# A change to a kernel

A Trainium2 kernel in raw Bass. Each change is traced through the code before it is run; then its result is given, and at the end why.

## The inputs

From the reference program:

~~~python
kernel_name = 'mk_adaln_attn_ffn_d1_seqx_r4_7d7228'
~~~

The reference program's inputs, by name, type and shape:

~~~text
x: float32 [4, 512, 256]
cond_512: float32 [4, 128]
L0_cond_down_project: float32 [256, 64]
L0_cond_down_gamma: float32 [128, 64]
L0_cond_down_beta: float32 [128, 64]
L0_cond_up_project: float32 [64, 256]
L0_cond_up_gamma: float32 [128, 256]
L0_cond_up_beta: float32 [128, 256]
L0_attn_Wp: float32 [256, 40]
L0_attn_bp: float32 [40]
L0_attn_Wv: float32 [256, 256]
L0_attn_Wo: float32 [256, 256]
L0_cond2_W_dec: float32 [128, 7710]
L0_cond2_b_dec: float32 [7710]
L0_cond2_V: float32 [30, 256]
L0_ffn_gate_w: float32 [8, 256]
L0_ffn_expert_w: float32 [8, 256, 256]
~~~

## The kernel

This version passes the check below.

~~~python
from contextlib import ExitStack
import concourse.bass as bass
from concourse import mybir
F32 = mybir.dt.float32
F16 = mybir.dt.float16
ALU = mybir.AluOpType
ACT = mybir.ActivationFunctionType
AX_X = mybir.AxisListType.X
P = 128
B, T, D = 4, 512, 256
TT = T // P
DC = D // P
HD = 64
H, DEPTH = 8, 5
DH = D // H
NF = 2 ** DEPTH
HG = 4
NG = H // HG
K = 30
KP = 32
E = 8
CW = 2 * P
U_COLS = D * K // 4
U_PIECE = U_COLS // 4
UNITS = [(g, *u) for chunk in (((0, 0, 256, True, False), (1, 128, 128, True, True)),
                               ((0, 256, 256, False, False), (1, 256, 256, False, False), (2, 256, 256, True, False),
                                (3, 384, 128, True, True))) for g in range(NG) for u in chunk]
BU = len(UNITS)
ALL = B * BU
BC = 2 * NG
RING = 4
LONG = 4
def unit(u):
    return u // BU, UNITS[u % BU]
def diagonals(u):
    return sum(unit(i)[1][4] for i in range(u + 1))
def chunks(u):
    return sum(unit(i)[1][5] for i in range(u + 1))
def place(u):
    first = u
    while first % BU and not unit(first - 1)[1][5]:
        first -= 1
    return chunks(u) - unit(u)[1][5], u - first
def long(m):
    return m % BC >= NG
def longs(m):
    return sum(long(i) for i in range(m + 1))
def adds(u):
    return sum(long(place(i)[0]) and place(i)[1] > 0 for i in range(min(u + 1, ALL)))
ALL_T, FIRST, SECOND = (0, 1, 2, 3), (0, 1), (2, 3)
PROLOGUE = [("cond",), ("xT", 0, 0), ("xT", 0, 1), ("gdn", (0,)), ("gup", 0), ("down", 0), ("gup", 1), ("up", 0, 0),
            ("up", 0, 1),
            ("VL", 0, 0), ("VL", 0, 1), ("VL", 0, 2), ("VL", 0, 3), ("feat", 0), ("xT", 1, 0), ("xT", 1, 1),
            ("gup", 2), ("gdn", (1, 2, 3)), ("phi", 0, 0), ("phi", 0, 1), ("down", 1), ("gup", 3), ("up", 1, 0),
            ("up", 1, 1), ("VL", 1, 0), ("U", 0), ("VL", 1, 1), ("U", 1), ("wT",), ("VL", 1, 2), ("U", 2), ("woT",),
            ("VL", 1, 3), ("U", 3), ("Q",), ("feat", 1), ("eT", 0), ("eT", 1), ("start",)]
def between(b):
    n1, n2, prv = b + 1, b + 2, b - 1
    gaps = [[] for _ in range(BU)]
    if n2 < B:
        gaps[0] += [("xT", n2, 0)]
        gaps[1] += [("xT", n2, 1)]
    if n1 < B:
        gaps[0] += [("phi", n1, 0)]
        gaps[1] += [("phi", n1, 1)]
    if b == 0:
        gaps[0] += [("eT", 4)]
        gaps[1] += [("G", 0)]
        gaps[2] += [("ubT",)]
        gaps[3] += [("eT", 5)]
        gaps[5] += [("eT", 6), ("Uadd",)]
        gaps[6] += [("WoU",), ("eT", 7)]
        gaps[9] += [("G", 1)]
    if prv >= 1:
        gaps[0] += [("out", prv - 1, 3)]
    if prv >= 0:
        gaps[2] += [("zT", prv, ALL_T)]
        gaps[3] += [("zs", prv, ALL_T)]
        gaps[4] += [("zo", prv, 0)]
        gaps[5] += [("zo", prv, 1)]
    if n2 < B:
        gaps[3] += [("down", n2)]
        gaps[4] += [("up", n2, 0)]
        gaps[5] += [("up", n2, 1)]
        gaps[6] += [("VL", n2, 0)]
        gaps[8] += [("VL", n2, 1)]
        gaps[10] += [("VL", n2, 2), ("VL", n2, 3)]
        gaps[11] += [("feat", n2)]
    if prv >= 0:
        gaps[6] += [("zoT", prv, 0)]
        gaps[7] += [("out", prv, 0), ("zoT", prv, 1)]
        gaps[9] += [("out", prv, 1)]
        gaps[11 if n2 < B else 10] += [("out", prv, 2)]
    if b == B - 1:
        gaps[7] += [("zT", b, FIRST)]
        gaps[8] += [("zs", b, FIRST), ("zo", b, 0)]
        gaps[11] += [("out", prv, 3), ("zoT", b, 0)]
    return gaps
ORDER = PROLOGUE + [("eT", 2), ("eT", 3)]
_open = []
for _b in range(B):
    for _i, _gap in enumerate(between(_b)):
        _u = _b * BU + _i
        ORDER += [("unit", _u)] + _open
        _m = place(_u)[0]
        _open = [("den", _m)] if UNITS[_i][5] and long(_m) else []
        ORDER += _gap
ORDER += _open + [("out", B - 1, 0), ("zT", B - 1, SECOND), ("zs", B - 1, SECOND), ("zo", B - 1, 1),
                  ("out", B - 1, 1), ("zoT", B - 1, 1), ("out", B - 1, 2), ("out", B - 1, 3)]
NO_BANK = ("unit", "den", "start", "Uadd", "feat", "zo")
EARLY = 6
WORK, _turns = {}, [0] * EARLY
for _n, _s in enumerate(s for s in ORDER if s[0] not in NO_BANK):
    _k = _n % (EARLY if _s in PROLOGUE else 2)
    WORK[_s] = (_n, _k, _turns[_k])
    _turns[_k] += 1
EARLY_TURNS = [1 + max(turn for _, k, turn in WORK.values() if k == i) for i in range(EARLY)]
def build(nc, x, cond, down_project, down_gamma, down_beta, up_project, up_gamma, up_beta, Wp, bp, Wv, Wo,
          W_dec, b_dec, V, gate_w, expert_w, out):
    with ExitStack() as ctx:
        def sb(name, shape, dt=F32):
            return ctx.enter_context(nc.sbuf_tensor(name, shape, dt))
        def ps(name, shape, dt=F32):
            return ctx.enter_context(nc.psum_tensor(name, shape, dt))
        def sem(name):
            return ctx.enter_context(nc.semaphore(name))
        x_nat = sb("x_nat", [P, B, TT, D])
        cond_nat = sb("cond_nat", [B, P])
        gam_dn = sb("gam_dn", [P, 2 * HD])
        gam_up = sb("gam_up", [P, 2 * D])
        dproj = sb("dproj", [P, DC, HD])
        uproj = sb("uproj", [P, D])
        w_vl = sb("w_vl", [P, DC, D + H * DEPTH])
        bp_b = sb("bp_b", [P, H * DEPTH])
        wo = sb("wo", [P, DC, D])
        wdec = sb("wdec", [P, (D + 1) * K])
        bdec = sb("bdec", [P, DC, K])
        bdec_row = sb("bdec_row", [B, K])
        v4 = sb("v4", [P, D])
        gate = sb("gate", [E, D])
        ex_nat = sb("ex_nat", [P, E, DC, D])
        ident = sb("ident", [P, P])
        level = sb("level", [P, HG, NF])
        level_d = sb("level_d", [P, HG * NF])
        rootc = sb("rootc", [P, 1])
        ones = sb("ones", [P, DH])
        rank8 = sb("rank8", [P, TT, E])
        cond_b = sb("cond_b", [P, B, P])
        cond_c = sb("cond_c", [P, KP])
        w_dn = sb("w_dn", [P, B, DC, HD])
        w_up = sb("w_up", [P, B, D])
        u_row = sb("u_row", [P, U_COLS + K])
        u_raw = sb("u_raw", [P, DC, B, K])
        u_w = sb("u_w", [P, DC, B, KP])
        ub_row = sb("ub_row", [B, TT, KP])
        ub_col = sb("ub_col", [P, B])
        wt = sb("wt", [P, DC * P + DC * E])
        wo_t = sb("wo_t", [P, DC, D])
        wo_u = sb("wo_u", [P, DC, B * KP])
        q_bd = sb("q_bd", [P, TT, E])
        ex_t = wdec[:, 0:E * DC * D].rearrange("p (e c f) -> p e c f", e=E, c=DC)
        tiles = wdec[:, E * DC * D:E * DC * D + 2 * HG * CW].rearrange("p (i h q) -> p i h q", i=2, h=HG)
        gexp = sb("gexp", [P, 2, D])
        x_t = sb("x_t", [P, B, DC, T])
        act_t = sb("act_t", [P, T // 2])
        h_t = sb("h_t", [P, DC, T])
        v_two = sb("v_two", [P, 2, TT, D])
        v_sb = [v_two[:, 0], v_two[:, 1], ex_nat[:, 0:2].rearrange("p e c d -> p (e c) d")]
        logit = sb("logit", [P, TT, H * DEPTH])
        sign = sb("sign", [P, TT * H, DEPTH])
        feat = sb("feat", [P, TT * H, NF])
        feat_h = sb("feat_h", [P, NG, 5 * T], F16)
        st = sb("st", [P, 2, NG, HG, 2 * T], F16)
        prob = sb("prob", [P, RING, HG, CW])
        rden = sb("rden", [P, CW])
        ctx_t = sb("ctx_t", [P, 2, NG, T])
        z_t = sb("z_t", [P, P])
        z_nat = sb("z_nat", [P, TT, KP])
        smax = sb("smax", [P, TT])
        kmax = sb("kmax", [P, TT])
        hit = sb("hit", [P, TT, E])
        key = sb("key", [P, TT, E])
        pick = sb("pick", [P, TT, E])
        zo = sb("zo", [P, TT, E, KP])
        zo_t = wdec[:, E * DC * D + 2 * HG * CW:E * DC * D + 2 * HG * CW + 2 * T].rearrange("p (c t) -> p c t", c=2)
        u_dram = nc.dram_tensor("u_scratch", (B, D * K), F32, kind="Internal").ap()
        s_ps = ps("s_ps", [P, 2, HG, CW])
        c_ps = [ps(f"c_ps{i}", [P, 2 * CW]) for i in range(2)]
        work = [ps(f"work{i}", [P, T]) for i in range(2)]
        work += [s_ps[:, i // 2, 2 * (i % 2):2 * (i % 2) + 2, :].rearrange("p h q -> p (h q)") for i in range(4)]
        ld_cond, ld_gdn, ld_gup, ld_dp, ld_up, ld_vl, ld_bp = [sem("ld_" + n) for n in
                                                             ("cond", "gdn", "gup", "dp", "up", "vl", "bp")]
        ld_wo, ld_wdec, ld_bdec, ld_v, ld_gate, ld_ex = [sem("ld_" + n) for n in
                                                         ("wo", "wdec", "bdec", "v", "gate", "ex")]
        ld_x = [sem(f"ld_x{b}") for b in range(B)]
        v_zero = sem("v_zero")
        ident_ready = sem("ident_ready")
        consts = sem("consts")
        rootc_ready = sem("rootc_ready")
        cond_ready = sem("cond_ready")
        wdn_ready = sem("wdn_ready")
        wup_ready = sem("wup_ready")
        filled = sem("filled")
        emptied = [sem(f"emptied{i}") for i in range(EARLY)]
        logit_ready = sem("logit_ready")
        sign_ready = sem("sign_ready")
        feat_ready = sem("feat_ready")
        stacked = [sem(f"stacked{b}") for b in range(B)]
        high_ready = sem("high_ready")
        copies_ready = sem("copies_ready")
        halves_ready = sem("halves_ready")
        scored = sem("scored")
        exped = sem("exped")
        masked = sem("masked")
        summed = sem("summed")
        added = sem("added")
        closed = sem("closed")
        ctx_ready = sem("ctx_ready")
        u_rows = sem("u_rows")
        u_stored = sem("u_stored")
        u_moved = sem("u_moved")
        u_ready = sem("u_ready")
        zo_ready = sem("zo_ready")
        chain_v = sem("chain_v")
        chain_p = sem("chain_p")
        stored = sem("stored")
        def full(eng, step):
            eng.wait_ge(filled, WORK[step][0] + 1)
        def done(eng, step):
            eng.wait_ge(emptied[WORK[step][1]], WORK[step][2] + 1)
        def bank(step):
            return work[WORK[step][1]]
        def empty(step):
            return emptied[WORK[step][1]]
        block = ctx.enter_context(nc.Block())
        @block.sync
        def _(sp):
            sp.dma_start(cond_nat[:], cond).then_inc(ld_cond, 16)
            sp.dma_start(x_nat[:, 0], x[0].rearrange("(t p) d -> p t d", p=P)).then_inc(ld_x[0], 16)
            sp.dma_start(gam_dn[:, 0:HD], down_gamma).then_inc(ld_gdn, 16)
            sp.dma_start(gam_dn[:, HD:2 * HD], down_beta).then_inc(ld_gdn, 16)
            sp.dma_start(w_vl[:, :, 0:D], Wv.rearrange("(c p) n -> p c n", p=P)).then_inc(ld_vl, 16)
            sp.dma_start(w_vl[:, :, D:], Wp.rearrange("(c p) n -> p c n", p=P)).then_inc(ld_vl, 16)
            sp.dma_start(x_nat[:, 1], x[1].rearrange("(t p) d -> p t d", p=P)).then_inc(ld_x[1], 16)
            sp.dma_start(wdec[:], W_dec).then_inc(ld_wdec, 16)
            sp.dma_start(ex_nat[:], expert_w.rearrange("e (c p) h -> p e c h", p=P)).then_inc(ld_ex, 16)
            for s in ORDER:
                if s[0] == "phi" and s[2] == NG - 1:
                    b = s[1]
                    sp.wait_ge(copies_ready, NG * (b + 1))
                    sp.wait_ge(halves_ready, NG * (b + 1))
                    if b >= 2:
                        sp.wait_ge(scored, BU * (b - 1))
                    for q, pair in enumerate((0, 1, 3, 2)):
                        for h in range(HG):
                            sp.dma_start(st[NF * q:NF * (q + 1), b % 2, :, h, :],
                                         feat_h[NF * h:NF * (h + 1), :, T * pair:T * (pair + 2)]
                                         ).then_inc(stacked[b], 16)
                    if b + 2 < B:
                        sp.dma_start(x_nat[:, b + 2], x[b + 2].rearrange("(t p) d -> p t d", p=P)
                                     ).then_inc(ld_x[b + 2], 16)
                elif s == ("U", 3):
                    done(sp, s)
                    for j in range(4):
                        sp.dma_start(u_dram[:, U_COLS * j:U_COLS * (j + 1)], u_row[KP * j:KP * j + B, 0:U_COLS]
                                     ).then_inc(u_stored, 16)
                    sp.wait_ge(u_stored, 16 * 4)
                    for c in range(DC):
                        sp.dma_start(u_raw[:, c], u_dram[:, P * K * c:P * K * (c + 1)].rearrange(
                            "b (p k) -> p b k", k=K)).then_inc(u_moved, 16)
                elif s[0] == "out":
                    _, b, t = s
                    done(sp, s)
                    sp.dma_start(out[b, P * t:P * (t + 1), :], x_nat[:, b, t, :]).then_inc(stored, 16)
            sp.wait_ge(stored, 16 * TT * B)
        @block.gpsimd
        def _(pool):
            nc.gpsimd.memset(ident[:], 0.0).then_inc(chain_p, 1)
            pool.wait_ge(chain_p, 1)
            nc.gpsimd.affine_select(out=ident[:], in_=ident[:], compare_op=ALU.not_equal, fill=1.0, base=0,
                                    pattern=[[-1, P]], channel_multiplier=1).then_inc(ident_ready, 1)
            nc.gpsimd.memset(v4[:], 0.0).then_inc(v_zero, 1)
            for m in range(DEPTH + 1):
                lo, hi = (0, 1) if m == 0 else (2 ** (m - 1), 2 ** m)
                c = (2.0 ** (1 - max(m, 1)) - 2.0 ** -DEPTH) / DEPTH
                nc.gpsimd.memset(level[:, :, lo:hi], c ** 0.5)
            for e in range(E):
                nc.gpsimd.memset(rank8[:, :, e:e + 1], float(E - e))
            nc.gpsimd.memset(feat[:, :, 0:1], 1.0)
            nc.gpsimd.memset(ones[:], 1.0)
            nc.gpsimd.memset(q_bd[:], 0.0)
            nc.gpsimd.memset(u_w[:], 0.0)
            nc.gpsimd.memset(ub_row[:], 0.0).then_inc(consts, 1)
            pool.wait_ge(v_zero, 1)
            pool.dma_start(bp_b[:], bp.rearrange("(a n) -> a n", a=1).broadcast_to([P, H * DEPTH])
                           ).then_inc(ld_bp, 16)
            pool.dma_start(wo[:], Wo.rearrange("(c p) n -> p c n", p=P)).then_inc(ld_wo, 16)
            for j in range(4):
                pool.dma_start(v4[KP * j:KP * j + K, :], V).then_inc(ld_v, 16)
            pool.dma_start(gate[:], gate_w).then_inc(ld_gate, 16)
            pool.dma_start(bdec[:], b_dec[0:D * K].rearrange("(c p k) -> p c k", p=P, k=K)).then_inc(ld_bdec, 16)
            pool.dma_start(bdec_row[:], b_dec[D * K:].rearrange("(a k) -> a k", a=1).broadcast_to([B, K])
                           ).then_inc(ld_bdec, 16)
            for s in ORDER:
                if s == ("start",) or s[0] == "unit":
                    for u in (0, 1) if s == ("start",) else (s[1] + 2,):
                        if u < ALL and unit(u)[1][4]:
                            pool.wait_ge(exped, u + 1)
                            tri = prob[:, u % RING, :, 0:P]
                            nc.gpsimd.affine_select(out=tri, in_=tri, compare_op=ALU.is_ge, fill=0.0, base=0,
                                                    pattern=[[0, HG], [1, P]], channel_multiplier=-1
                                                    ).then_inc(masked, 1)
                elif s[0] == "zo":
                    _, b, hf = s
                    done(pool, ("zs", b, ALL_T if b < B - 1 else SECOND if hf else FIRST))
                    for t in (2 * hf, 2 * hf + 1):
                        ins = nc.gpsimd.tensor_tensor(zo[:, t], z_nat[:, t:t + 1, :].broadcast_to([P, E, KP]),
                                                      pick[:, t, :].unsqueeze(2).broadcast_to([P, E, KP]), ALU.mult)
                    ins.then_inc(zo_ready, 1)
        @block.scalar
        def _(act):
            act.dma_start(gam_up[:, 0:D], up_gamma).then_inc(ld_gup, 16)
            act.dma_start(gam_up[:, D:2 * D], up_beta).then_inc(ld_gup, 16)
            act.dma_start(dproj[:], down_project.rearrange("(c p) n -> p c n", p=P)).then_inc(ld_dp, 16)
            act.dma_start(uproj[0:HD, :], up_project).then_inc(ld_up, 16)
            act.dma_start(uproj[HD:2 * HD, :], up_project).then_inc(ld_up, 16)
            for s in ORDER:
                if s == ("start",) or s[0] == "unit":
                    for u in (0, 1) if s == ("start",) else (s[1] + 2,):
                        if u < ALL:
                            n = unit(u)[1][3]
                            act.wait_ge(scored, u + 1)
                            if u >= RING:
                                act.wait_ge(summed, u - RING + 1)
                                if adds(u - RING + 1):
                                    act.wait_ge(added, adds(u - RING + (place(u - RING)[1] == 0)))
                            nc.scalar.activation(prob[:, u % RING, :, 0:n], s_ps[:, u % 2, :, 0:n],
                                                 ACT.Exp).then_inc(exped, 1)
                elif s[0] == "xT" and s[1] > 0:
                    full(act, s)
                    nc.scalar.copy(x_t[:, s[1], s[2], :], bank(s)[:]).then_inc(empty(s), 1)
                elif s[0] == "down":
                    full(act, s)
                    nc.scalar.activation(act_t[:], bank(s)[:, 0:T // 2], ACT.Relu).then_inc(empty(s), 1)
                elif s[0] == "VL":
                    _, b, t = s
                    full(act, s)
                    act.wait_ge(logit_ready, TT * b + t + 1)
                    nc.scalar.copy(v_sb[b % 3][:, t, :], bank(s)[:, 0:D]).then_inc(empty(s), 1)
                    if t == TT - 1:
                        if b >= 1:
                            act.wait_ge(feat_ready, b)
                        nc.scalar.activation(sign[:], logit[:].rearrange("p t (h l) -> p (t h) l", l=DEPTH),
                                             ACT.Tanh, scale=0.5).then_inc(sign_ready, 1)
                elif s[0] == "phi":
                    _, b, g = s
                    slots = feat_h[:, g, :].rearrange("p (n t) -> p n t", t=T)
                    if b == 0 and g == 0:
                        act.wait_ge(rootc_ready, 1)
                    full(act, s)
                    if b >= 1:
                        act.wait_ge(stacked[b - 1], 16 * 4 * HG)
                    nc.scalar.activation(slots[:, 0, :], bank(s)[:], ACT.Copy, scale=rootc[:]).then_inc(high_ready, 1)
                    act.wait_ge(high_ready, NG * b + g + 1)
                    nc.scalar.copy(slots[:, 1, :], slots[:, 0, :])
                    nc.scalar.copy(slots[:, 4, :], slots[:, 0, :]).then_inc(copies_ready, 1)
                elif s[0] == "wT":
                    full(act, s)
                    nc.scalar.copy(wt[:], bank(s)[:, 0:DC * (P + E)]).then_inc(empty(s), 1)
                elif s[0] == "woT":
                    full(act, s)
                    nc.scalar.copy(wo_t[:].rearrange("p c n -> p (c n)"), bank(s)[:]).then_inc(empty(s), 1)
                elif s[0] == "eT":
                    full(act, s)
                    nc.scalar.copy(ex_t[:, s[1]].rearrange("p c n -> p (c n)"), bank(s)[:]).then_inc(empty(s), 1)
                elif s[0] == "zT":
                    _, b, ts = s
                    rows = slice(KP * ts[0], KP * (ts[-1] + 1))
                    if b == 0:
                        done(act, ("ubT",))
                    full(act, s)
                    nc.scalar.activation(z_t[rows, :], bank(s)[rows, 0:P], ACT.Identity, bias=ub_col[rows, b:b + 1]
                                         ).then_inc(empty(s), 1)
                elif s[0] == "zoT":
                    full(act, s)
                    nc.scalar.copy(zo_t[:, :, CW * s[2]:CW * (s[2] + 1)], bank(s)[:].rearrange("p (e t) -> p e t", e=2)
                                   ).then_inc(empty(s), 1)
        @block.vector
        def _(dve):
            links = [0]
            def link(ins):
                links[0] += 1
                ins.then_inc(chain_v, 1)
                dve.wait_ge(chain_v, links[0])
            def normalise(m):
                b, g, half = m // BC, m % NG, m % BC // NG
                if m >= 1:
                    dve.wait_ge(ctx_ready, m)
                link(nc.vector.reciprocal(rden[:], c_ps[m % 2][:, CW:2 * CW]))
                nc.vector.tensor_tensor(ctx_t[:, b % 2, g, CW * half:CW * (half + 1)], c_ps[m % 2][:, 0:CW], rden[:],
                                        ALU.mult).then_inc(ctx_ready, 1)
            dve.wait_ge(consts, 1)
            dve.wait_ge(ident_ready, 1)
            link(nc.vector.tensor_tensor(level_d[:], level[:].rearrange("p h f -> p (h f)"), ident[:], ALU.mult))
            nc.vector.reduce_sum(rootc[:], level_d[:], AX_X).then_inc(rootc_ready, 1)
            nc.vector.memset(cond_c[:], 0.0)
            for s in ORDER:
                kind = s[0]
                if kind == "cond":
                    full(dve, s)
                    link(nc.vector.tensor_copy(cond_b[:], bank(s)[:, 0:B].unsqueeze(2).broadcast_to([P, B, P])))
                    nc.vector.tensor_copy(cond_c[:, 0:B], bank(s)[:, 0:B]).then_inc(empty(s), 1)
                elif kind == "xT" and s[1] == 0:
                    full(dve, s)
                    nc.vector.tensor_copy(x_t[:, 0, s[2], :], bank(s)[:]).then_inc(empty(s), 1)
                elif kind == "gdn":
                    g = bank(s)[:].rearrange("p (b n) -> p b n", b=B)
                    dve.wait_ge(ld_dp, 16)
                    full(dve, s)
                    for b in s[1]:
                        ins = nc.vector.tensor_tensor(w_dn[:, b], dproj[:],
                                                      g[:, b:b + 1, 0:HD].broadcast_to([P, DC, HD]), ALU.mult)
                    link(ins)
                    for b in s[1]:
                        ins = nc.vector.tensor_tensor(w_dn[:, b], w_dn[:, b],
                                                      g[:, b:b + 1, HD:2 * HD].broadcast_to([P, DC, HD]), ALU.add)
                    ins.then_inc(empty(s), 1)
                elif kind == "gup":
                    b = s[1]
                    dve.wait_ge(ld_up, 32)
                    full(dve, s)
                    link(nc.vector.tensor_tensor(w_up[:, b, :], uproj[:], bank(s)[:, 0:D], ALU.mult))
                    nc.vector.tensor_tensor(w_up[:, b, :], w_up[:, b, :], bank(s)[:, D:2 * D], ALU.add
                                            ).then_inc(empty(s), 1)
                elif kind == "up":
                    _, b, j = s
                    full(dve, s)
                    half = slice(T // 2 * j, T // 2 * (j + 1))
                    nc.vector.tensor_tensor(h_t[:, :, half], bank(s)[:].rearrange("p (c t) -> p c t", c=DC),
                                            x_t[:, b, :, half], ALU.add).then_inc(empty(s), 1)
                elif kind == "VL":
                    _, b, t = s
                    if t == 0:
                        dve.wait_ge(ld_bp, 16)
                        if b >= 1:
                            dve.wait_ge(sign_ready, b)
                    full(dve, s)
                    nc.vector.tensor_tensor(logit[:, t, :], bank(s)[:, D:D + H * DEPTH], bp_b[:], ALU.add
                                            ).then_inc(logit_ready, 1)
                elif kind == "phi":
                    _, b, g = s
                    slots = feat_h[:, g, :].rearrange("p (n t) -> p n t", t=T)
                    dve.wait_ge(high_ready, NG * b + g + 1)
                    nc.vector.scalar_tensor_tensor(out=slots[:, 2, :], in0=bank(s)[:], scalar=rootc[:],
                                                   in1=slots[:, 0, :], op0=ALU.mult, op1=ALU.subtract
                                                   ).then_inc(empty(s), 1)
                    done(dve, s)
                    nc.vector.tensor_copy(slots[:, 3, :], slots[:, 2, :]).then_inc(halves_ready, 1)
                elif kind == "Q":
                    full(dve, s)
                    for j in range(TT):
                        ins = nc.vector.tensor_copy(q_bd[KP * j:KP * j + KP, j, :], bank(s)[KP * j:KP * j + KP, 0:E])
                    ins.then_inc(empty(s), 1)
                elif kind == "U":
                    m = s[1]
                    if m == 3:
                        dve.wait_ge(ld_bdec, 32)
                        full(dve, s)
                        nc.vector.tensor_tensor(ub_row[:, :, 0:K],
                                                bank(s)[0:B, U_PIECE:U_PIECE + K].unsqueeze(1).broadcast_to([B, TT, K]),
                                                bdec_row[:].unsqueeze(1).broadcast_to([B, TT, K]), ALU.add)
                    full(dve, s)
                    nc.vector.tensor_copy(u_row[:, U_PIECE * m:U_PIECE * (m + 1)], bank(s)[:, 0:U_PIECE]
                                          ).then_inc(empty(s), 1)
                elif kind == "ubT":
                    full(dve, s)
                    nc.vector.tensor_copy(ub_col[:], bank(s)[:, 0:B]).then_inc(empty(s), 1)
                elif kind == "Uadd":
                    dve.wait_ge(u_moved, 16 * DC)
                    for c in range(DC):
                        ins = nc.vector.tensor_tensor(u_w[:, c, :, 0:K], u_raw[:, c],
                                                      bdec[:, c:c + 1, :].broadcast_to([P, B, K]), ALU.add)
                    ins.then_inc(u_ready, 1)
                elif kind == "WoU":
                    full(dve, s)
                    nc.vector.tensor_copy(wo_u[:].rearrange("p c n -> p (c n)"), bank(s)[:, 0:DC * P]
                                          ).then_inc(empty(s), 1)
                elif kind == "G":
                    full(dve, s)
                    nc.vector.tensor_tensor(gexp[:, s[1], :], bank(s)[:, 0:D], v4[:], ALU.add
                                            ).then_inc(empty(s), 1)
                elif kind == "start":
                    pass
                elif kind == "unit":
                    u = s[1]
                    m, i = place(u)
                    if not long(m) and unit(u)[1][5]:
                        dve.wait_ge(summed, u + 1)
                        normalise(m)
                    v = u + 1
                    if v < ALL and long(place(v)[0]) and place(v)[1] > 0:
                        m, i = place(v)
                        _, (_, _, _, n, diagonal, _) = unit(v)
                        dve.wait_ge(exped, v + 1)
                        if diagonal:
                            dve.wait_ge(masked, diagonals(v))
                        if i > 1:
                            dve.wait_ge(added, adds(v) - 1)
                        acc = tiles[:, m % 2, :, CW - n:CW]
                        other = prob[:, (v - 1) % RING, :, 0:n] if i == 1 else acc
                        nc.vector.tensor_tensor(acc, other, prob[:, v % RING, :, 0:n], ALU.add).then_inc(added, 1)
                elif kind == "den":
                    dve.wait_ge(closed, longs(s[1]))
                    normalise(s[1])
                elif kind == "zs":
                    _, b, ts = s
                    nt = len(ts)
                    span = slice(ts[0], ts[-1] + 1)
                    sc = bank(s)[:, P:P + nt * E].rearrange("p (t e) -> p t e", e=E)
                    full(dve, s)
                    if b >= 1:
                        dve.wait_ge(zo_ready, 2 * b)
                    nc.vector.tensor_copy(z_nat[:, span, :].rearrange("p t k -> p (t k)"), bank(s)[:, 0:KP * nt])
                    link(nc.vector.reduce_max(smax[:, span], sc, AX_X))
                    link(nc.vector.tensor_tensor(hit[:, span], sc,
                                                 smax[:, span].unsqueeze(2).broadcast_to([P, nt, E]), ALU.is_ge))
                    link(nc.vector.tensor_tensor(key[:, span], hit[:, span], rank8[:, span], ALU.mult))
                    link(nc.vector.reduce_max(kmax[:, span], key[:, span], AX_X))
                    nc.vector.tensor_tensor(pick[:, span], key[:, span],
                                            kmax[:, span].unsqueeze(2).broadcast_to([P, nt, E]),
                                            ALU.is_equal).then_inc(empty(s), 1)
                elif kind == "out":
                    _, b, t = s
                    full(dve, s)
                    nc.vector.tensor_tensor(x_nat[:, b, t, :], bank(s)[:, 0:D], x_nat[:, b, t, :], ALU.add
                                            ).then_inc(empty(s), 1)
                elif kind == "feat":
                    b = s[1]
                    dve.wait_ge(sign_ready, b + 1)
                    if b >= 1:
                        full(dve, ("phi", b - 1, NG - 1))
                    link(nc.vector.tensor_copy(feat[:, :, 1:2], sign[:, :, 0:1]))
                    for i in range(1, DEPTH):
                        n = 2 ** i
                        ins = nc.vector.tensor_tensor(feat[:, :, n:2 * n], feat[:, :, 0:n],
                                                      sign[:, :, i:i + 1].broadcast_to([P, TT * H, n]), ALU.mult)
                        if i < DEPTH - 1:
                            link(ins)
                    ins.then_inc(feat_ready, 1)
        @block.tensor
        def _(pe):
            def mm(o, w, r, start=True, stop=True):
                return nc.tensor.matmul(o, w, r, start=start, stop=stop, skip_group_check=True)
            def scores(u):
                b, (g, kt, q0, n, _, _) = unit(u)
                if u % BU == 0:
                    pe.wait_ge(stacked[b], 16 * 4 * HG)
                if u >= 2:
                    pe.wait_ge(exped, u - 1)
                else:
                    for k in (2 + 2 * u, 3 + 2 * u):
                        pe.wait_ge(emptied[k], EARLY_TURNS[k])
                for h in range(HG):
                    ins = mm(s_ps[:, u % 2, h, 0:n],
                             st[:, b % 2, g, h, P * kt:P * (kt + 1)], st[:, b % 2, g, h, T + q0:T + q0 + n])
                ins.then_inc(scored, 1)
            def context(u):
                b, (g, kt, q0, n, diagonal, last) = unit(u)
                m, _ = place(u)
                if diagonal:
                    pe.wait_ge(masked, diagonals(u))
                pe.wait_ge(exped, u + 1)
                if kt == 0:
                    if m >= 2:
                        pe.wait_ge(ctx_ready, m - 1)
                    if u % BU == 0:
                        done(pe, ("VL", b, TT - 1))
                lo = q0 % CW
                for h in range(HG):
                    ins = mm(c_ps[m % 2][DH * h:DH * (h + 1), lo:lo + n],
                             v_sb[b % 3][:, kt, DH * (HG * g + h):DH * (HG * g + h + 1)], prob[:, u % RING, h, 0:n],
                             start=(kt == 0), stop=last)
                if not long(m):
                    for h in range(HG):
                        ins = mm(c_ps[m % 2][DH * h:DH * (h + 1), CW + lo:CW + lo + n], ones[:],
                                 prob[:, u % RING, h, 0:n], start=False, stop=last)
                ins.then_inc(summed, 1)
            def denominators(m):
                pe.wait_ge(added, (LONG - 1) * longs(m))
                for h in range(HG):
                    ins = mm(c_ps[m % 2][DH * h:DH * (h + 1), CW:2 * CW], ones[:], tiles[:, m % 2, h, :], start=False)
                ins.then_inc(closed, 1)
            pe.wait_ge(ident_ready, 1)
            for s in ORDER:
                kind = s[0]
                if kind == "start":
                    pe.wait_ge(consts, 1)
                    scores(0)
                    scores(1)
                    continue
                if kind == "unit":
                    context(s[1])
                    if s[1] + 2 < ALL:
                        scores(s[1] + 2)
                    continue
                if kind == "den":
                    denominators(s[1])
                    continue
                if kind in NO_BANK:
                    continue
                _, k, turn = WORK[s]
                o = bank(s)
                if turn:
                    pe.wait_ge(emptied[k], turn)
                if kind == "cond":
                    pe.wait_ge(ld_cond, 16)
                    ins = nc.tensor.transpose(o[:, 0:B], cond_nat[:], ident[0:B, 0:B])
                elif kind == "gdn":
                    done(pe, ("cond",))
                    pe.wait_ge(ld_gdn, 32)
                    for b in s[1]:
                        ins = mm(o[:, P * b:P * (b + 1)], cond_b[:, b, :], gam_dn[:])
                elif kind == "gup":
                    if s[1] == 0:
                        pe.wait_ge(ld_gup, 32)
                    ins = mm(o[:], cond_b[:, s[1], :], gam_up[:])
                elif kind == "xT":
                    _, b, c = s
                    if c == 0:
                        pe.wait_ge(ld_x[b], 16)
                    for t in range(TT):
                        ins = nc.tensor.transpose(o[:, P * t:P * (t + 1)], x_nat[:, b, t, P * c:P * (c + 1)], ident[:])
                elif kind == "down":
                    b = s[1]
                    if b <= 1:
                        done(pe, ("gdn", (0,) if b == 0 else (1, 2, 3)))
                    for c in range(DC):
                        done(pe, ("xT", b, c))
                    for c in range(DC):
                        for j in range(2):
                            ins = mm(o[HD * j:HD * (j + 1), 0:T // 2], w_dn[:, b, c, :],
                                     x_t[:, b, c, T // 2 * j:T // 2 * (j + 1)], start=(c == 0), stop=(c == DC - 1))
                elif kind == "up":
                    _, b, j = s
                    if j == 0:
                        done(pe, ("gup", b))
                        done(pe, ("down", b))
                    for c in range(DC):
                        ins = mm(o[:, T // 2 * c:T // 2 * (c + 1)], w_up[HD * j:HD * (j + 1), b, P * c:P * (c + 1)],
                                 act_t[HD * j:HD * (j + 1), :])
                elif kind == "VL":
                    _, b, t = s
                    if t == 0:
                        if b == 0:
                            pe.wait_ge(ld_vl, 32)
                        done(pe, ("up", b, 0))
                        done(pe, ("up", b, 1))
                    for c in range(DC):
                        ins = mm(o[:, 0:D + H * DEPTH], h_t[:, c, P * t:P * (t + 1)], w_vl[:, c, :],
                                 start=(c == 0), stop=(c == DC - 1))
                elif kind == "phi":
                    _, b, g = s
                    pe.wait_ge(feat_ready, b + 1)
                    for t in range(TT):
                        ins = nc.tensor.transpose(
                            o[:, P * t:P * (t + 1)],
                            feat[:, H * t + HG * g:H * t + HG * (g + 1), :].rearrange("p h f -> p (h f)"), ident[:])
                elif kind == "wT":
                    pe.wait_ge(ld_v, 16 * 4)
                    pe.wait_ge(ld_gate, 16)
                    for c in range(DC):
                        nc.tensor.transpose(o[:, P * c:P * (c + 1)], v4[:, P * c:P * (c + 1)], ident[:])
                        ins = nc.tensor.transpose(o[:, DC * P + E * c:DC * P + E * (c + 1)],
                                                  gate[:, P * c:P * (c + 1)], ident[0:E, 0:E])
                elif kind == "woT":
                    pe.wait_ge(ld_wo, 16)
                    for d in range(DC):
                        for c in range(DC):
                            ins = nc.tensor.transpose(o[:, D * d + P * c:D * d + P * (c + 1)],
                                                      wo[:, c, P * d:P * (d + 1)], ident[:])
                elif kind == "Q":
                    done(pe, ("wT",))
                    for c in range(DC):
                        ins = mm(o[:, 0:E], wt[:, P * c:P * (c + 1)], wt[:, DC * P + E * c:DC * P + E * (c + 1)],
                                 start=(c == 0), stop=(c == DC - 1))
                elif kind == "U":
                    m = s[1]
                    if m == 0:
                        pe.wait_ge(ld_wdec, 16)
                    for j in range(4):
                        lo = U_COLS * j + U_PIECE * m
                        ins = mm(o[KP * j:KP * (j + 1), 0:U_PIECE], cond_c[:], wdec[:, lo:lo + U_PIECE])
                    if m == 3:
                        ins = mm(o[0:KP, U_PIECE:U_PIECE + K], cond_c[:], wdec[:, D * K:(D + 1) * K])
                elif kind == "ubT":
                    done(pe, ("U", 3))
                    ins = nc.tensor.transpose(o[:, 0:B], ub_row[:].rearrange("b j k -> b (j k)"), ident[0:B, 0:B])
                elif kind == "WoU":
                    pe.wait_ge(u_ready, 1)
                    done(pe, ("woT",))
                    for c in range(DC):
                        for d in range(DC):
                            ins = mm(o[:, P * c:P * (c + 1)], wo_t[:, d, P * c:P * (c + 1)],
                                     u_w[:, d].rearrange("p b k -> p (b k)"), start=(d == 0), stop=(d == DC - 1))
                elif kind == "eT":
                    e = s[1]
                    if e == 0:
                        pe.wait_ge(ld_ex, 16)
                    for hc in range(DC):
                        for fc in range(DC):
                            ins = nc.tensor.transpose(o[:, D * hc + P * fc:D * hc + P * (fc + 1)],
                                                      ex_nat[:, e, fc, P * hc:P * (hc + 1)], ident[:])
                elif kind == "G":
                    for e in range(4):
                        done(pe, ("eT", 4 * s[1] + e))
                    for hc in range(DC):
                        for j in range(4):
                            ins = mm(o[KP * j:KP * (j + 1), 0:D], wt[:, P * hc:P * hc + KP],
                                     ex_t[:, 4 * s[1] + j, hc, :], start=(hc == 0), stop=(hc == DC - 1))
                elif kind == "zT":
                    _, b, ts = s
                    if b == 0:
                        done(pe, ("ubT",))
                        done(pe, ("WoU",))
                    pe.wait_ge(ctx_ready, BC * b + (NG if ts == FIRST else BC))
                    for c in range(2 * DC):
                        for t in ts:
                            tok = slice(P * t, P * (t + 1))
                            w = u_w[:, c, b, :] if c < DC else wo_u[:, c - DC, KP * b:KP * (b + 1)]
                            r = x_t[:, b, c, tok] if c < DC else ctx_t[:, b % 2, c - DC, tok]
                            ins = mm(o[KP * t:KP * (t + 1), 0:P], w, r, start=(c == 0), stop=(c == 2 * DC - 1))
                elif kind == "zs":
                    _, b, ts = s
                    done(pe, ("zT", b, ts))
                    if b == 0:
                        done(pe, ("Q",))
                    rows = slice(KP * ts[0], KP * (ts[-1] + 1))
                    nc.tensor.transpose(o[:, 0:KP * len(ts)], z_t[rows, :], ident[rows, rows])
                    ins = mm(o[:, P:P + len(ts) * E], z_t[rows, :],
                             q_bd[rows, ts[0]:ts[-1] + 1].rearrange("p t e -> p (t e)"))
                elif kind == "zoT":
                    _, b, hf = s
                    pe.wait_ge(zo_ready, 2 * b + hf + 1)
                    for e in range(2):
                        for i in range(2):
                            ins = nc.tensor.transpose(
                                o[:, CW * e + P * i:CW * e + P * (i + 1)],
                                zo[:, 2 * hf + i, 4 * e:4 * e + 4, :].rearrange("p e k -> p (e k)"), ident[:])
                elif kind == "out":
                    _, b, t = s
                    if b == 0 and t == 0:
                        done(pe, ("G", 0))
                        done(pe, ("G", 1))
                    tok = slice(P * t, P * (t + 1))
                    for c in range(2 * DC):
                        if c == DC:
                            done(pe, ("zoT", b, t // 2))
                        w = ctx_t[:, b % 2, c, tok] if c < DC else zo_t[:, c - DC, tok]
                        r = wo[:, c, :] if c < DC else gexp[:, c - DC, :]
                        ins = mm(o[:, 0:D], w, r, start=(c == 0), stop=(c == 2 * DC - 1))
                ins.then_inc(filled, 1)
NAMES = ["x", "cond_512", "L0_cond_down_project", "L0_cond_down_gamma", "L0_cond_down_beta", "L0_cond_up_project",
         "L0_cond_up_gamma", "L0_cond_up_beta", "L0_attn_Wp", "L0_attn_bp", "L0_attn_Wv", "L0_attn_Wo",
         "L0_cond2_W_dec", "L0_cond2_b_dec", "L0_cond2_V", "L0_ffn_gate_w", "L0_ffn_expert_w"]
def kernel(**inputs):
    import numpy as np
    import concourse.bacc as bacc
    from concourse.bass_utils import run_bass_kernel_spmd as run
    nc = bacc.Bacc("TRN2", target_bir_lowering=False, num_devices=1)
    arrays, args = {}, []
    for name in NAMES:
        a = np.ascontiguousarray(inputs[name])
        arrays["in_" + name] = a
        args.append(nc.dram_tensor("in_" + name, a.shape, mybir.dt.from_np(a.dtype), kind="ExternalInput").ap())
    args.append(nc.dram_tensor("out_x", (B, T, D), F32, kind="ExternalOutput").ap())
    build(nc, *args)
    return run(nc, [arrays], core_ids=[0]).results[0]["out_x"]
~~~

## The check

Each version is built for the chip and then run in the instruction-level simulator with its race detector on. The run must end, and the outputs must be finite and agree with the reference within bounds. A version can fail by a data race, a semaphore race, a deadlock, NaN or inf, wrong values, a read of memory that it has not written, or a refusal by the build. The simulator fills memory that was never written with NaN and refuses most reads of bytes that still belong to an earlier tile. The race detector takes semaphore waits and drains, with what follows from them, as order. Queue order serves between TensorE's matmuls and transposes, except in the row-tile case below; on another engine it does not order a compute instruction's write after an earlier compute instruction's read, whatever the distance. It also counts as data races, when nothing orders them, two engines on one PSUM bank and 32-partition quadrant, reads included; two matmuls from different row tiles of one tiling mode into one bank and quadrant; and two Pool instructions in which different Q7 cores both read or both write the same 16 partitions, the cores being counted from each operand's start partition. A wait on an engine's compute instruction covers its earlier compute instructions. Most reads of SBUF or PSUM bytes last written under another tensor's name are refused, padding included.

## Change 1, to the kernel above

~~~diff
--- before.py
+++ after.py
@@ -101,12 +101,18 @@
 for _b in range(B):
     for _i, _gap in enumerate(between(_b)):
         _u = _b * BU + _i
-        ORDER += [("unit", _u)] + _open
+        if _u % 2:
+            ORDER += _open
+            _open = []
+        ORDER += [("unit", _u)] + _gap
         _m = place(_u)[0]
-        _open = [("den", _m)] if UNITS[_i][5] and long(_m) else []
-        ORDER += _gap
+        if UNITS[_i][5] and long(_m):
+            _open = [("den", _m)]
 ORDER += _open + [("out", B - 1, 0), ("zT", B - 1, SECOND), ("zs", B - 1, SECOND), ("zo", B - 1, 1),
                   ("out", B - 1, 1), ("zoT", B - 1, 1), ("out", B - 1, 2), ("out", B - 1, 3)]
+def pair(step):
+    first = 0 if step == ("start",) else step[1] + 1
+    return [u for u in (first, first + 1) if first % 2 == 0 and u < ALL]
 NO_BANK = ("unit", "den", "start", "Uadd", "feat", "zo")
 EARLY = 6
 WORK, _turns = {}, [0] * EARLY
@@ -303,7 +309,7 @@
                            ).then_inc(ld_bdec, 16)
             for s in ORDER:
                 if s == ("start",) or s[0] == "unit":
-                    for u in (0, 1) if s == ("start",) else (s[1] + 2,):
+                    for u in pair(s):
                         if u < ALL and unit(u)[1][4]:
                             pool.wait_ge(exped, u + 1)
                             tri = prob[:, u % RING, :, 0:P]
@@ -326,7 +332,7 @@
             act.dma_start(uproj[HD:2 * HD, :], up_project).then_inc(ld_up, 16)
             for s in ORDER:
                 if s == ("start",) or s[0] == "unit":
-                    for u in (0, 1) if s == ("start",) else (s[1] + 2,):
+                    for u in pair(s):
                         if u < ALL:
                             n = unit(u)[1][3]
                             act.wait_ge(scored, u + 1)
@@ -492,23 +498,23 @@
                 elif kind == "start":
                     pass
                 elif kind == "unit":
-                    u = s[1]
-                    m, i = place(u)
-                    if not long(m) and unit(u)[1][5]:
-                        dve.wait_ge(summed, u + 1)
-                        normalise(m)
-                    v = u + 1
-                    if v < ALL and long(place(v)[0]) and place(v)[1] > 0:
-                        m, i = place(v)
-                        _, (_, _, _, n, diagonal, _) = unit(v)
-                        dve.wait_ge(exped, v + 1)
-                        if diagonal:
-                            dve.wait_ge(masked, diagonals(v))
-                        if i > 1:
-                            dve.wait_ge(added, adds(v) - 1)
-                        acc = tiles[:, m % 2, :, CW - n:CW]
-                        other = prob[:, (v - 1) % RING, :, 0:n] if i == 1 else acc
-                        nc.vector.tensor_tensor(acc, other, prob[:, v % RING, :, 0:n], ALU.add).then_inc(added, 1)
+                    for u in (s[1] - 1, s[1]) if s[1] % 2 else ():
+                        m, i = place(u)
+                        if not long(m) and unit(u)[1][5]:
+                            dve.wait_ge(summed, u + 1)
+                            normalise(m)
+                    for v in pair(s):
+                        if long(place(v)[0]) and place(v)[1] > 0:
+                            m, i = place(v)
+                            _, (_, _, _, n, diagonal, _) = unit(v)
+                            dve.wait_ge(exped, v + 1)
+                            if diagonal:
+                                dve.wait_ge(masked, diagonals(v))
+                            if i > 1:
+                                dve.wait_ge(added, adds(v) - 1)
+                            acc = tiles[:, m % 2, :, CW - n:CW]
+                            other = prob[:, (v - 1) % RING, :, 0:n] if i == 1 else acc
+                            nc.vector.tensor_tensor(acc, other, prob[:, v % RING, :, 0:n], ALU.add).then_inc(added, 1)
                 elif kind == "den":
                     dve.wait_ge(closed, longs(s[1]))
                     normalise(s[1])
@@ -599,9 +605,11 @@
                     scores(1)
                     continue
                 if kind == "unit":
-                    context(s[1])
-                    if s[1] + 2 < ALL:
-                        scores(s[1] + 2)
+                    if s[1] % 2:
+                        context(s[1] - 1)
+                        context(s[1])
+                    for u in pair(s):
+                        scores(u)
                     continue
                 if kind == "den":
                     denominators(s[1])
~~~

### Trace

1. The hunks in order.
   - ORDER loop: `den` steps are now flushed before the next odd unit, and a step's gap follows its unit directly.
   - `pair(step)`: new helper returning units first and first+1 when `first` is even.
   - Pool: the masks on `prob` follow `pair`.
   - Scalar: the exps from `s_ps` into `prob` follow `pair`.
   - Vector: odd steps normalise for units s-1 and s (`c_ps`, `rden`, `ctx_t`), then add for s+1 and s+2 into `tiles` (`added`).
   - Tensor: odd steps run context(s-1), context(s), then scores(s+1), scores(s+2).

2. Constants. UNITS holds chunks of 2, 2, 4 and 4 units, so BU=12, ALL=48, BC=4. Chunks begin at 0, 2, 4, 8, all even, and 12 is even, so a pair never straddles a chunk or a batch. m=2 is units 4-7 and m=3 is units 8-11; both are long. Diagonals are 1, 3, 6, 7, 10, 11.

3. Does `pair` cover each unit once? `start` gives 0,1; unit 1 gives 2,3; unit 23 gives 24,25; unit 45 gives 46,47; unit 47 has first=48 and gives none. Even units have an odd `first` and give none. Every engine uses the same list. The Sync loop has a local `pair` in `for q, pair in enumerate(...)`, but that belongs to another function, which never calls the helper. Name and coverage are sound.

4. Do the work banks move? `unit` and `den` are in NO_BANK, and the gaps keep their relative order, so WORK's index, bank and turn are the same. `emptied` and `filled` values stand.

5. Scores against exp on `s_ps`. At step 1 scores(2) waits `exped` >= 1 and scores(3) waits >= 2; `start` on Scalar supplies both. At step s, scores(s+2) waits `exped` >= s+1, supplied at step s-2. The wait also shows that exp(u-2) has finished reading the two banks of `s_ps[:, u % 2]`. exp(u) waits `scored` u+1. There is no bank conflict, and the dependency goes backwards only.

6. Is a ring slot of `prob` overwritten early? Exp(8) needs `summed` >= 5 (context(4), Tensor step 5) and `added` >= adds(5)=1 (add 5, now at Vector step 3); it runs at step 7. Exp(9) needs `summed` 6 and `added` 1. Exp(10) needs adds(6)=2 and exp(11) adds(7)=3, both from step 5. Exp(12), overwriting unit 8 with i=0, needs adds(9)=4, from step 7. Unit 4's second reader, add 5, is covered by `place(u - RING)[1] == 0`. Exp(6) and exp(7) find adds(3)=adds(4)=0; units 2 and 3 have no add, so context alone matters. Masks on the old slot precede `summed` because context waits `masked`.

7. Could Vector and Scalar block each other? Vector step s waits `exped` up to s+3 from Scalar step s. Scalar step s waits adds up to s-1, issued at Vector step s-2, and contexts up to s-1, issued at Tensor step s. Tensor step s waits for exps and masks from step s-2 or earlier. Masks at Pool step s wait only for exps. No cycle arises inside a step.

8. Context and `ctx_ready`. Context(4), m=2, needs 1: normalise(0), step 1. Context(8), m=3, needs 2: normalise(1), step 3. Context(12), m=4, at step 13 needs 3: normalise(2), at `den` 2 before unit 9. Context(14), m=5, at step 15 needs 4: normalise(3), at `den` 3 before unit 13. Context(16) needs 5: normalise(4), step 13. Vector's sequence stays 0, 1, 2, 3, 4, as `dve.wait_ge(ctx_ready, m)` requires. At the tail, `den` 15 is flushed after unit 47 and before `zT` SECOND, which needs 16.

9. Does the delayed `den` spoil a PSUM bank? Den(2) writes `c_ps[0]` columns 256-511 with start=False. Context(4) opened the bank with start=True, clearing the bits of each quadrant's whole bank, as the Trainium skill's PSUM page has it, so the first write there overwrites. Between context(7) and `den` 2 nothing opens `c_ps[0]`: context(8) follows den and uses `c_ps[1]`. For m=3, context(12) on `c_ps[0]` follows den(3) on Tensor. Short chunks normalise after `summed` u+1 of their last unit, while the pair's contexts use that same chunk and the next writer of that bank waits `ctx_ready`. Vector reads never meet Tensor writes in one bank.

10. `tiles` reuse. Adds 5, 6, 7 fill `tiles[0]`, and den(2) waits `added` >= 3. Den(3) waits 6, supplied by adds 9 at step 7 and 10, 11 at step 9. Could add 17 (m=6, `tiles[0]`, Vector step 15) overtake den(2)'s read? Vector's own `dve.wait_ge(closed, longs(s[1]))` at `den` 2 came earlier and closes it. Back-to-back adds 6 and 7 read and write `acc`; `dve.wait_ge(added, adds(v) - 1)` orders them. The first write of `tiles` over `wdec` is one step earlier, at step 3, yet the U matmuls reading `wdec` were passed by `full(dve, s)` in the prologue.

11. Do gaps now run too early? `zT` of the previous batch is in gap 2; its `ctx_ready` 4(b+1) comes from `den` before unit 12b'+1 of the next batch b'. For b=3, `zT` FIRST in gap 7 needs 14, given at step 39. Gap 8's `zs` FIRST uses only that. All inputs are issued earlier.

12. `v_sb` reuse. VL(b+2) begins in gap 6 of batch b and replaces batch b-1's values; its last contexts run at step 12b-1, and the Scalar copy waits `filled` of a later matmul. That orders it. Context(12b) still waits VL(b,3).

13. `ctx_t` reuse. Out(b-2,3) in gap 0 of batch b reads tokens 384-511 of `ctx_t[b%2]`. Normalise for batch b starts at step 12b+1, after Vector's `full` for that `out`. Den(3) of b-1, now after gap 0, writes the other parity. No overlap.

14. `st` reuse. Phi(b,1)'s copies wait `scored` >= 12(b-1), whose last unit 12(b-1)-1 is scored by step 12(b-1)-3, before that gap. Scores(12b), at step 12b-1, waits `stacked[b]`, started in gap 1 of batch b-1. No deadlock and no early overwrite.

15. Weighing. No race, cycle or changed value turns up. The riskiest move is the delayed `den` across the batch boundary beside context(12) and context(14); `pe.wait_ge(ctx_ready, m - 1)` closes it, with `closed` protecting `tiles`. The forecast is a pass.

Verdict before the run: it passes the check (chance of passing: 93 in 100).

### Result

The version passed the check. It also gave the right result on a Trainium2 chip.

## Why change 1 passed

A near version deadlocked:

~~~text
DeadlockException: Deadlock detected!
simulate(): machine quiescent with 35 timeline(s) still parked — deadlock:
  core 0 I-1317: parked on SemWait { wait: SyncWait { sync_type: semaphore, id: 125, ant_name: Some("emptied0"), wait_mode: sem_ge_imm, wait_value: Some(8), wait_reg: None }, receive_overhead_ns: 29 }
  core 0 I-220: parked on SemWait { wait: SyncWait { sync_type: semaphore, id: 142, ant_name: Some("exped"), wait_mode: sem_ge_imm, wait_value: Some(3), wait_reg: None }, receive_overhead_ns: 35 }
[cut]
~~~

From that version to this one (the hunks that bear on the fault; one other is left out):

~~~diff
--- before.py
+++ after.py
@@ -111,4 +111,7 @@
 ORDER += _open + [("out", B - 1, 0), ("zT", B - 1, SECOND), ("zs", B - 1, SECOND), ("zo", B - 1, 1),
                   ("out", B - 1, 1), ("zoT", B - 1, 1), ("out", B - 1, 2), ("out", B - 1, 3)]
+def pair(step):
+    first = 0 if step == ("start",) else step[1] + 1
+    return [u for u in (first, first + 1) if first % 2 == 0 and u < ALL]
 NO_BANK = ("unit", "den", "start", "Uadd", "feat", "zo")
 EARLY = 6
@@ -307,5 +310,5 @@
             for s in ORDER:
                 if s == ("start",) or s[0] == "unit":
-                    for u in (0, 1) if s == ("start",) else (s[1] + 2,):
+                    for u in pair(s):
                         if u < ALL and unit(u)[1][4]:
                             pool.wait_ge(exped, u + 1)
@@ -330,5 +333,5 @@
             for s in ORDER:
                 if s == ("start",) or s[0] == "unit":
-                    for u in (0, 1) if s == ("start",) else (s[1] + 2,):
+                    for u in pair(s):
                         if u < ALL:
                             n = unit(u)[1][3]
@@ -606,7 +609,6 @@
                         context(s[1] - 1)
                         context(s[1])
-                        for u in (s[1] + 1, s[1] + 2):
-                            if u < ALL:
-                                scores(u)
+                    for u in pair(s):
+                        scores(u)
                     continue
                 if kind == "den":
~~~

The easiest place to break was the gap between an even unit and the next odd one. Tensor now issues scores(2) and scores(3) only at unit 1, yet gap 0 still holds `("xT", 2, 0)`, `("phi", 1, 0)` and `("eT", 4)`. `for u in pair(s):` on Scalar and Tensor keeps this right: `pair(("unit", 0))` is empty, so Scalar reaches the gap copies without waiting for scores(2).

The near version kept `(s[1] + 2,)` on Scalar. At unit 0 it waited for `scored` 3, which Tensor could give only after gap 0. Counting WORK turns, xT(2,0) is bank 0 turn 7 and eT(4) is bank 0 turn 8. Tensor therefore waited for `emptied0` >= 8, an increment owed by Scalar's copy of xT(2,0), queued behind the exp. This is the printed wait of I-1317, likely Tensor at eT(4). I-220's wait for `exped` 3 is likely Pool's mask of unit 2, a bystander of that cycle.

The rule comes from the code: each engine walks ORDER in sequence, so one that drains work banks must not wait at a step for something Tensor issues only after that step's gap, if Tensor's work in that gap needs a bank that this engine has still to drain behind its wait. The ring, `c_ps` and `tiles` also hold, through the waits on `summed`, `added`, `ctx_ready` and `closed`.

The trace in hindsight. The forecast was right. Step 3 decided it: even units yield none and all engines share the list.
Step 2 is false in "Diagonals are 1, 3, 6, 7, 10, 11": units 0 and 2 are diagonal too, giving 0, 1, 2, 3, 6, 7, 10, 11.
Step 7 is false in "contexts up to s-1, issued at Tensor step s": exp(s+2) waits `summed` s-1, which is context(s-2), issued at Tensor step s-2; exp(9) at step 7 needs context(5). The highest add needed is s-2, not "adds up to s-1". Step 7 also left the gap copies out of its cycle search, the place where the near version hung.
The pass settles the delayed `den` doubt of step 15 for this schedule.

To carry over. When score production is regrouped by pairs, regroup its waiting consumers at the same steps, and trace the bank-draining work in each gap between an early wait and the later producer.
